# Staging buffers and load order of the convolution phase rearranged, tap loading regrouped, and the gate bias sum moved to GpSimd

A Trainium2 kernel in raw Bass, reviewed for correctness before it was run.

## The reference

~~~python
import numpy as np
import jax
import jax.numpy as jnp
def _softmax(x, axis=-1):
    return jax.nn.softmax(x, axis=axis)
def _gelu(x):
    return jax.nn.gelu(x, approximate=True)
def _silu(x):
    return jax.nn.silu(x)
def _sigmoid(x):
    return jax.nn.sigmoid(x)
def _layernorm(x, axis=-1, eps=1e-05):
    m = jnp.mean(x, axis=axis, keepdims=True)
    v = jnp.var(x, axis=axis, keepdims=True)
    return (x - m) / jnp.sqrt(v + eps)
def _scatter_add(tgt, idx, src, axis=0):
    return tgt.at[idx].add(src)
def _segment_sum(src, seg, n):
    return jax.ops.segment_sum(src, seg, n)
kernel_name = 'mk_cond_resid_d2_seqx_r4_56b5e0'
def setup_inputs(seed: int=0):
    np.random.seed(seed)
    _w = jnp.asarray
    def _rec_inputs():
        import jax
        import jax.numpy as jnp
        _rk = jax.random.key(seed)
        x = -0.000125 + 0.9999 * jax.random.normal(jax.random.fold_in(_rk, 1), (128, 64, 512), jnp.float32)
        _lenS = 64 - jax.random.randint(jax.random.fold_in(_rk, 7), (128,), 0, max(1, 64 // 4) + 1, jnp.int32)
        _lenS2 = 64 - jax.random.randint(jax.random.fold_in(_rk, 8), (128,), 0, max(1, 64 // 4) + 1, jnp.int32)
        cond_2048 = 0.000782532 + 0.100527 * jax.random.normal(jax.random.fold_in(_rk, 11), (128, 512), jnp.float32)
        return (x, cond_2048)
    x, cond_2048 = _rec_inputs()
    def _L0_cond_setup():
        import jax, jax.numpy as jnp
        import numpy as np
        key = jax.random.key(seed)
        k1, k2, k3 = jax.random.split(key, 3)
        B, L, D, K = (4, 1024, 512, 4)
        x = jax.random.normal(k1, (B, L, D), dtype=jnp.float32)
        w = jax.random.normal(k2, (K, 1, D), dtype=jnp.float32) * 0.1
        b = jax.random.normal(k3, (D,), dtype=jnp.float32) * 0.1
        return {'x': x, 'w': w, 'b': b}
    _L0_cond_all = _L0_cond_setup()
    _L0_cond_in = {k: v for k, v in _L0_cond_all.items() if k in ('b',)}
    del _L0_cond_all
    def _L1_cond_setup():
        import jax, jax.numpy as jnp
        import numpy as np
        B, T, D = (16, 128, 512)
        key = jax.random.key(seed)
        k0, k1, k2, k3 = jax.random.split(key, 4)
        scale = 1.0 / np.sqrt(D)
        return {'initial_state': jax.random.normal(k0, (B, D), jnp.float32), 'inputs': jax.random.normal(k1, (B, T, D), jnp.float32), 'W_ih': jax.random.normal(k2, (D, 3 * D), jnp.float32) * scale, 'W_hh': jax.random.normal(k3, (D, 3 * D), jnp.float32) * scale, 'b_ih': jnp.zeros((3 * D,), jnp.float32), 'b_hh': jnp.zeros((3 * D,), jnp.float32)}
    _L1_cond_all = _L1_cond_setup()
    _L1_cond_in = {k: v for k, v in _L1_cond_all.items() if k in ('W_ih', 'W_hh', 'b_ih', 'b_hh')}
    del _L1_cond_all
    return {'x': x, 'cond_2048': cond_2048, 'L0_cond_b': _L0_cond_in['b'], 'L1_cond_W_ih': _L1_cond_in['W_ih'], 'L1_cond_W_hh': _L1_cond_in['W_hh'], 'L1_cond_b_ih': _L1_cond_in['b_ih'], 'L1_cond_b_hh': _L1_cond_in['b_hh']}
def reference(x, cond_2048, L0_cond_b, L1_cond_W_ih, L1_cond_W_hh, L1_cond_b_ih, L1_cond_b_hh):
    import jax
    import jax.numpy as jnp
    def _L0_cond_ref(x, w, b):
        import jax, jax.numpy as jnp
        import numpy as np
        K = w.shape[0]
        D = x.shape[-1]
        y = jax.lax.conv_general_dilated(x, w, window_strides=(1,), padding=[(K - 1, 0)], feature_group_count=D, dimension_numbers=('NWC', 'WIO', 'NWC'))
        return y + b
    def _L1_cond_ref(initial_state, inputs, W_ih, W_hh, b_ih, b_hh):
        import jax, jax.numpy as jnp
        import numpy as np
        B, T, D = (16, 128, 512)
        def cell(h, x):
            gi = x @ W_ih + b_ih
            gh = h @ W_hh + b_hh
            i_r, i_z, i_n = jnp.split(gi, 3, axis=-1)
            h_r, h_z, h_n = jnp.split(gh, 3, axis=-1)
            r = jax.nn.sigmoid(i_r + h_r)
            z = jax.nn.sigmoid(i_z + h_z)
            n = jnp.tanh(i_n + r * h_n)
            h_new = (1.0 - z) * n + z * h
            return (h_new, h_new)
        xs = jnp.swapaxes(inputs, 0, 1)
        _, hs = jax.lax.scan(cell, initial_state, xs)
        return jnp.swapaxes(hs, 0, 1)
    x = x + _L0_cond_ref(x, cond_2048[:, None, :], L0_cond_b)
    x = x + _L1_cond_ref(cond_2048, x, L1_cond_W_ih, L1_cond_W_hh, L1_cond_b_ih, L1_cond_b_hh)
    return x
_drawn_inputs = setup_inputs
def setup_inputs(seed=0):
    import zlib
    import numpy as np
    out = dict(_drawn_inputs(seed))
    spreads = {'L1_cond_b_ih': (0.0, 0.1), 'L1_cond_b_hh': (0.0, 0.272)}
    factors = {}
    for name, (base, spread) in spreads.items():
        noise = np.random.default_rng([zlib.crc32(name.encode()), seed]).standard_normal(out[name].shape)
        drawn = base * np.exp(spread * noise) if base else spread * noise
        out[name] = jnp.asarray(drawn.astype(out[name].dtype))
    for name, factor in factors.items():
        out[name] = (out[name] * factor).astype(out[name].dtype)
    return out
~~~

## The kernel before

This version passed the check below.

~~~python
from contextlib import ExitStack
import concourse.bass as bass
from concourse import mybir
P = 128
F32 = mybir.dt.float32
F32R = mybir.dt.float32r
ALU = mybir.AluOpType
ACT = mybir.ActivationFunctionType
KW = 4
RING = 4
SLICE = 32
PIECE = 8
BANK = 512
def conv_residual_gru(
    nc: bass.Bass,
    x: bass.AP,
    taps: bass.AP,
    conv_b: bass.AP,
    w_ih: bass.AP,
    w_hh: bass.AP,
    b_ih: bass.AP,
    b_hh: bass.AP,
    out: bass.AP,
):
    B, T, D = x.shape
    K = taps.shape[0]
    NG = w_ih.shape[1]
    assert B == P and 2 * T == P and NG == 3 * D and D == 4 * P == BANK and K >= T and taps.shape[1] == D
    KB = D // P
    CH = D // (2 * P)
    GROUPS = P // SLICE
    PIECES = SLICE // PIECE
    NPIECE = CH * GROUPS * PIECES
    QUAD = 32
    QUADS = P // QUAD
    BPAIRS = BANK // P
    NBANK = CH * P // BPAIRS
    PBANKS = PIECE // BPAIRS
    STRIPS = P // SLICE
    def x_strip(k, q):
        c, g = k // 2, k % 2 * 2 + q // 2
        return c * 2 * P + q % 2 * P + g * SLICE
    R, Z, N = 0, D, 2 * D
    GROUP_BANKS = NBANK // (CH * GROUPS)
    GCOLS = T * 2 * SLICE
    xres = nc.dram_tensor("xres", [2, KB, B, T, 2 * SLICE], F32, kind="Internal").ap()
    top = [2048]
    def place(name, cols, dtype=F32, parts=P):
        t = nc.alloc_sbuf_tensor_at(name, [parts, cols], dtype, offset=top[0])
        top[0] += cols * KW
        return t
    x0_at = top[0]
    x_sb = [place(f"x_sb{c}", B * P) for c in range(CH)]
    x1_at = x0_at + B * P * KW
    toep1_at = top[0]
    top[0] += T * P * KW
    diag_at = top[0]
    diag = [place(f"diag{n}", PIECE * P) for n in range(2)]
    conv_bias = place("conv_bias", D)
    ident = place("ident", P + T)
    window_at = top[0]
    window = place("window", P + T, F32R)
    in_matrix = place("in_matrix", T)
    taps_at = top[0]
    taps_hi, taps_lo = (place(n, CH * P, F32R) for n in ("taps_hi", "taps_lo"))
    toep0_at = top[0]
    top[0] = toep1_at
    toep_span = place("toep_span", (toep0_at - toep1_at) // KW + T * P)
    to_toep0 = (toep0_at - toep1_at) // KW
    toep = [toep_span[:, to_toep0:to_toep0 + T * P], toep_span[:, 0:T * P]]
    stage_at = top[0]
    stages = [place("stage0", GCOLS)]
    assert top[0] <= nc.SBUF_PARTITION_SIZE_BYTES - 64
    QUARTER = B // 4
    assert QUARTER * P == GCOLS
    top[0] = x1_at + 2 * GCOLS * KW
    stages += [place(f"stage{n}", GCOLS) for n in (1, 2)]
    assert top[0] == toep1_at
    top[0] = x0_at
    kept = place("kept", GROUPS * GCOLS)
    top[0] = x0_at + (GROUPS - 1) * GCOLS * KW
    stages.append(place("stage3", GCOLS))
    STAGE_OF = (1, 2, 0, 3)
    assert top[0] <= x1_at
    top[0] = stage_at
    taps_sb = place("taps_sb", CH * P)
    taps_plus = place("taps_plus", CH * P)
    lag0_row = place("lag0_row", 1)
    top[0] = taps_at
    h = place("h", D)
    assert top[0] <= toep0_at
    top[0] = x0_at
    x_quads = [place(f"x_quads{n}", D) for n in range(RING)]
    xT = place("xT", D)
    assert top[0] <= x0_at + GCOLS * KW
    top[0] = window_at
    x0_stored = place("x0_stored", D // 2)
    assert top[0] <= taps_at
    top[0] = toep0_at
    raw = [place(f"w_{name}_raw", KB * NG) for name in ("ih", "hh")]
    assert top[0] <= stage_at + GCOLS * KW
    top[0] = x1_at
    hi, lo = [], []
    for name in ("ih", "hh"):
        hi.append(place(f"w_{name}_hi", KB * NG, F32R))
        lo.append(place(f"w_{name}_lo", KB * NG, F32R))
    assert top[0] <= diag_at
    top[0] = diag_at
    hT_hi, hT_lo, xT_hi, xT_lo = (place(n, D, F32R) for n in ("hT_hi", "hT_lo", "xT_hi", "xT_lo"))
    x0_kept = place("x0_kept", D // 2)
    assert top[0] <= diag_at + (2 * PIECE * P + D) * KW
    top[0] = toep0_at
    xt = [place(f"xt{n}", D) for n in range(RING)]
    bias_ih, bias_hh = place("bias_ih", NG), place("bias_hh", NG)
    assert top[0] <= toep0_at + KB * NG * KW
    out_t = [place(f"out_t{n}", D) for n in range(RING)]
    pre_r, pre_z, r, z, n_gate = (place(n, D) for n in ("pre_r", "pre_z", "r", "z", "n_gate"))
    new_h, new_x, reset_h, pre_n = (place(n, D) for n in ("new_h", "new_x", "reset_h", "pre_n"))
    h_less_n = place("h_less_n", D)
    assert top[0] <= stage_at + GCOLS * KW
    def stage(g):
        if g >= GROUPS:
            return kept[:, (g - GROUPS) * GCOLS:(g - GROUPS + 1) * GCOLS]
        return stages[STAGE_OF[g]][:, :]
    ctx = ExitStack()
    with ctx:
        bank = [ctx.enter_context(nc.psum_tensor(f"bank{n}", [P, BANK], F32)) for n in range(8)]
        ps_r, ps_z, ps_in, ps_hn, ps_xT, ps_hT = bank[:6]
        def sem(name):
            return ctx.enter_context(nc.semaphore(name))
        taps_loaded = sem("taps_loaded")
        lag0_row_set = sem("lag0_row_set")
        taps_plus_ready = sem("taps_plus_ready")
        taps_hi_ready = sem("taps_hi_ready")
        taps_lo_ready = sem("taps_lo_ready")
        window_ready = sem("window_ready")
        in_matrix_set = sem("in_matrix_set")
        x_loaded = [sem(f"x_loaded{c}") for c in range(CH)]
        shift_done = sem("shift_done")
        toep_even_ready = sem("toep_even_ready")
        toep_odd_ready = sem("toep_odd_ready")
        bias_loaded = sem("bias_loaded")
        diag_zeroed = sem("diag_zeroed")
        ident_set = sem("ident_set")
        diag_ready = sem("diag_ready")
        conv_done = sem("conv_done")
        stage_ready = sem("stage_ready")
        xres_stored = [sem(f"xres_stored{g}") for g in range(CH * GROUPS)]
        early_stored = sem("early_stored")
        raw_loaded = [sem(f"raw_loaded_{name}") for name in ("ih", "hh")]
        w_hi_ready = sem("w_hi_ready")
        w_lo_ready = sem("w_lo_ready")
        h0_loaded = sem("h0_loaded")
        x0_stored_loaded = sem("x0_stored_loaded")
        x0_kept_ready = sem("x0_kept_ready")
        gate_bias_loaded = sem("gate_bias_loaded")
        bias_rz_ready = sem("bias_rz_ready")
        xt_loaded = [sem(f"xt_loaded{n}") for n in range(RING)]
        x_quads_loaded = [sem(f"x_quads_loaded{n}") for n in range(RING)]
        xT0_done = sem("xT0_done")
        xT_ready = sem("xT_ready")
        xT_hi_ready = sem("xT_hi_ready")
        xT_lo_ready = sem("xT_lo_ready")
        hT_done = sem("hT_done")
        hT_hi_ready = sem("hT_hi_ready")
        hT_lo_ready = sem("hT_lo_ready")
        gi_done = sem("gi_done")
        gh_r_done = sem("gh_r_done")
        gh_n_done = sem("gh_n_done")
        gh_z_done = sem("gh_z_done")
        new_x_ready = sem("new_x_ready")
        pre_r_ready = sem("pre_r_ready")
        r_ready = sem("r_ready")
        new_h_ready = sem("new_h_ready")
        reset_h_ready = sem("reset_h_ready")
        pre_n_ready = sem("pre_n_ready")
        n_ready = sem("n_ready")
        h_less_n_ready = sem("h_less_n_ready")
        pre_z_ready = sem("pre_z_ready")
        z_ready = sem("z_ready")
        z_part_ready = sem("z_part_ready")
        h_ready = sem("h_ready")
        out_ready = sem("out_ready")
        out_stored = [sem(f"out_stored{n}") for n in range(RING)]
        ROUNDS = T // RING
        assert T % RING == 0 and ROUNDS >= 3
        def rounds(eng, first, body):
            if first:
                for u in range(RING):
                    body(0, u)
            with eng.Fori(1 if first else 0, ROUNDS - 1) as i:
                for u in range(RING):
                    body(i, u)
            for u in range(RING):
                body(ROUNDS - 1, u)
        def last(i, u):
            return not isinstance(i, bass.RuntimeValue) and i == ROUNDS - 1 and u == RING - 1
        def split_order(which):
            parts = [(k, g) for k in range(KB) for g in (R, Z, N)] if which == 0 else \
                    [(k, g) for g in (R, N, Z) for k in range(KB)]
            return [slice(k * NG + g, k * NG + g + D) for k, g in parts]
        block = ctx.enter_context(nc.Block())
        def to_toeplitz(copy, u):
            first = toep_span[:, u * P:(u + 1) * P]
            both = bass.AP(first.tensor, first.offset, [first.ap[0], [to_toep0, CH], [1, P]])
            return copy(both, bank[u % 8][:, 0:CH * P].rearrange("p (c i) -> p c i", c=CH), in_matrix[:, u:u + 1])
        def load_taps(eng, c):
            for half in range(2):
                ch = (2 * c + half) * P
                eng.dma_start(taps_sb[half * T:(half + 1) * T, (1 - c) * P:(2 - c) * P],
                              taps[K - T:K, ch:ch + P]).then_inc(taps_loaded, 16)
        @block.sync
        def _(sp):
            def load_x(c, b0, b1):
                for half in range(2):
                    ch = (2 * c + half) * P
                    sp.dma_start(
                        x_sb[c][half * T:(half + 1) * T, b0 * P:b1 * P].rearrange("s (b i) -> s b i", i=P),
                        x[b0:b1, :, ch:ch + P].rearrange("b s i -> s b i"),
                    ).then_inc(x_loaded[c], 16)
            def store_group(g):
                sp.wait_ge(stage_ready, (g + 1) * GROUP_BANKS)
                sp.dma_start(xres[g % 2, g // 2].rearrange("b u e -> b (u e)"), stage(g)).then_inc(xres_stored[g], 16)
            load_taps(sp, 0)
            load_x(0, 0, B)
            load_x(1, 0, 2 * QUARTER)
            store_group(0)
            store_group(1)
            sp.wait_ge(xres_stored[0], 16)
            load_x(1, 2 * QUARTER, 3 * QUARTER)
            sp.wait_ge(xres_stored[1], 16)
            load_x(1, 3 * QUARTER, B)
            store_group(2)
            store_group(3)
            def store_times(g, u0, u1, done):
                columns = slice(u0 * 2 * SLICE, u1 * 2 * SLICE)
                sp.dma_start(xres[g % 2, g // 2, :, u0:u1, :].rearrange("b u e -> b (u e)"),
                             stage(g)[:, columns]).then_inc(done, 16)
            store_group(GROUPS)
            sp.wait_ge(diag_ready, NPIECE // CH)
            sp.wait_ge(xres_stored[2], 16)
            for which, w in enumerate((w_ih, w_hh)):
                for k in range(KB):
                    for q in range(STRIPS):
                        row = k * P + q * SLICE if which else x_strip(k, q)
                        sp.dma_start(raw[which][q * SLICE:(q + 1) * SLICE, k * NG:(k + 1) * NG],
                                     w[row:row + SLICE, :]).then_inc(raw_loaded[which], 16)
            def load_xt(u, back):
                for g in range(2):
                    sp.dma_start(
                        xt[u][:, :].rearrange("b (k g e) -> b g k e", k=KB, g=2)[:, g],
                        xres[g, :, :, bass.ds(back, 1), :].rearrange("k b o e -> b k (o e)"),
                    ).then_inc(xt_loaded[u], 16)
            def load_x_quads(u, back):
                for q in range(QUADS):
                    g, e = q // 2, q % 2 * SLICE
                    sp.dma_start(
                        x_quads[u][q * QUAD:(q + 1) * QUAD, :].rearrange("p (w a) -> p w a", a=SLICE),
                        xres[g, :, :, bass.ds(back, 1), e:e + SLICE].rearrange("k (Q p) o a -> p (k Q) (o a)", Q=QUADS),
                    ).then_inc(x_quads_loaded[u], 16)
            sp.dma_start(h[:, :], taps).then_inc(h0_loaded, 16)
            sp.wait_ge(xres_stored[3], 16)
            for g in range(2):
                sp.dma_start(x0_stored[:, :].rearrange("b (k g e) -> b g k e", g=2, e=2 * SLICE)[:, g],
                             xres[g, 0:KB // CH, :, T - 1, :].rearrange("k b e -> b k e")).then_inc(x0_stored_loaded, 16)
            late_groups = range(GROUPS + 1, CH * GROUPS)
            sp.wait_ge(stage_ready, NBANK)
            for g in late_groups:
                store_times(g, T - RING, T, early_stored)
            sp.wait_ge(early_stored, 16 * len(late_groups))
            sp.wait_ge(xres_stored[GROUPS], 16)
            sp.wait_ge(x0_kept_ready, 1)
            load_x_quads(1, T - 2)
            sp.wait_ge(w_lo_ready, KB * 3)
            for b, bias in ((b_ih, bias_ih), (b_hh, bias_hh)):
                sp.dma_start(bias[:, :], b.partition_broadcast(P)).then_inc(gate_bias_loaded, 16)
            load_xt(0, T - 1)
            load_x_quads(2, T - 3)
            load_xt(1, T - 2)
            load_x_quads(3, T - 4)
            for t in (2, 3):
                load_xt(t, T - 1 - t)
            for g in late_groups:
                store_times(g, 0, T - RING, xres_stored[g])
            for g in late_groups:
                sp.wait_ge(xres_stored[g], 16)
            def step(i, u):
                sp.wait_ge(out_ready, i * RING + u + 1)
                t = i * RING + u
                sp.dma_start(out[:, bass.ds(t, 1), :].rearrange("b o d -> b (o d)"),
                             out_t[u][:, :]).then_inc(out_stored[u], 16)
                if isinstance(i, bass.RuntimeValue) or i < ROUNDS - 1:
                    load_xt(u, T - 1 - RING - u - i * RING)
                    load_x_quads(u, T - 1 - RING - u - i * RING)
            rounds(sp, False, step)
            for u in range(RING):
                sp.wait_ge(out_stored[u], 16 * ROUNDS)
        @block.gpsimd
        def _(pool):
            def ones_where(out, base, pattern):
                return nc.gpsimd.affine_select(out=out, in_=out, compare_op=ALU.not_equal, fill=1.0, base=base,
                                               pattern=pattern, channel_multiplier=1)
            nc.gpsimd.memset(lag0_row[:, :], 0.0).then_inc(lag0_row_set, 1)
            for n in range(2):
                pool.wait_ge(lag0_row_set, n + 1)
                ones_where(lag0_row[:, :], 1 - (n + 1) * T, [[0, 1]]).then_inc(lag0_row_set, 1)
            nc.gpsimd.memset(ident[:, :], 0.0).then_inc(ident_set, 1)
            pool.wait_ge(ident_set, 1)
            ones_where(ident[:, :], 0, [[-1, P + T]]).then_inc(ident_set, 1)
            nc.gpsimd.memset(in_matrix[:, :], 1.0).then_inc(in_matrix_set, 1)
            pool.wait_ge(in_matrix_set, 1)
            nc.gpsimd.affine_select(out=in_matrix[0:T, :], in_=in_matrix[0:T, :], compare_op=ALU.is_ge, fill=0.0,
                                    base=T - 1, pattern=[[-1, T]], channel_multiplier=-1).then_inc(in_matrix_set, 1)
            pool.wait_ge(in_matrix_set, 2)
            for n in range(2):
                nc.gpsimd.memset(diag[n][:, :], 0.0).then_inc(diag_zeroed, 1)
        @block.scalar
        def _(act):
            load_taps(act, 1)
            act.dma_start(conv_bias[:, :], conv_b.partition_broadcast(P)).then_inc(bias_loaded, 16)
            act.wait_ge(ident_set, 2)
            nc.scalar.activation(window[:, :], ident[:, :], ACT.Copy).then_inc(window_ready, 1)
            act.wait_ge(taps_plus_ready, 1)
            nc.scalar.activation(taps_hi[:, :], taps_plus[:, :], ACT.Copy).then_inc(taps_hi_ready, 1)
            act.wait_ge(in_matrix_set, 2)
            for u in range(0, T, 2):
                act.wait_ge(shift_done, u + 1)
                to_toeplitz(lambda o, i, m: nc.scalar.activation(o, i, ACT.Identity, scale=m),
                            u).then_inc(toep_even_ready, 1)
            act.wait_ge(diag_zeroed, 2)
            for p in range(NPIECE):
                c, i0 = p // (NPIECE // CH), p % (NPIECE // CH) * PIECE
                if p == 0:
                    act.wait_ge(toep_even_ready, T // 2)
                    act.wait_ge(toep_odd_ready, T // 2)
                if p >= 2:
                    act.wait_ge(conv_done, (p - 1) * PBANKS)
                for half in range(2):
                    rows = slice(half * T, (half + 1) * T)
                    m = nc.scalar.activation(
                        diag[p % 2][rows, :].rearrange("s (i h u) -> s i h u", i=PIECE, h=2)[:, :, half, :],
                        toep[c][rows].rearrange("s (u i) -> s i u", u=T)[:, i0:i0 + PIECE, :], ACT.Copy)
                m.then_inc(diag_ready, 1)
            act.wait_ge(conv_done, NBANK)
            for which in range(2):
                act.wait_ge(raw_loaded[which], 16 * KB * STRIPS)
                for n, cols in enumerate(split_order(which)):
                    nc.scalar.activation(hi[which][:, cols], raw[which][:, cols], ACT.Copy).then_inc(w_hi_ready, 1)
                    if which == 0 and n == 2:
                        act.wait_ge(xT0_done, 1)
                        nc.scalar.activation(xT_hi[:, :], ps_xT[:, :], ACT.Copy).then_inc(xT_hi_ready, 1)
                        act.wait_ge(hT_done, 1)
                        nc.scalar.activation(hT_hi[:, :], ps_hT[:, :], ACT.Copy).then_inc(hT_hi_ready, 1)
            def step(i, u):
                t = i * RING + u
                act.wait_ge(pre_r_ready, t + 1)
                nc.scalar.activation(r[:, :], pre_r[:, :], ACT.Sigmoid).then_inc(r_ready, 1)
                if not last(i, u):
                    act.wait_ge(xT_ready, t + 1)
                    nc.scalar.activation(xT_hi[:, :], xT[:, :], ACT.Copy).then_inc(xT_hi_ready, 1)
                act.wait_ge(pre_n_ready, t + 1)
                nc.scalar.activation(n_gate[:, :], pre_n[:, :], ACT.Tanh).then_inc(n_ready, 1)
                act.wait_ge(pre_z_ready, t + 1)
                nc.scalar.activation(z[:, :], pre_z[:, :], ACT.Sigmoid).then_inc(z_ready, 1)
                if not last(i, u):
                    act.wait_ge(hT_done, t + 2)
                    nc.scalar.activation(hT_hi[:, :], ps_hT[:, :], ACT.Copy).then_inc(hT_hi_ready, 1)
            rounds(act, False, step)
        @block.vector
        def _(dve):
            dve.wait_ge(taps_loaded, 16 * 2 * CH)
            dve.wait_ge(lag0_row_set, 3)
            nc.vector.tensor_scalar(taps_plus[:, :], taps_sb[:, :], lag0_row[:, 0:1], None,
                                    ALU.add).then_inc(taps_plus_ready, 1)
            dve.wait_ge(taps_hi_ready, 1)
            nc.vector.tensor_tensor(taps_lo[:, :], taps_plus[:, :], taps_hi[:, :].bitcast(F32),
                                    ALU.subtract).then_inc(taps_lo_ready, 1)
            dve.wait_ge(in_matrix_set, 2)
            for u in range(1, T, 2):
                dve.wait_ge(shift_done, u + 1)
                to_toeplitz(lambda o, i, m: nc.vector.tensor_scalar(o, i, m, None, ALU.mult),
                            u).then_inc(toep_odd_ready, 1)
            dve.wait_ge(bias_loaded, 16)
            def low_part(lo_out, full, hi_in, hi_ready, lo_ready, count):
                dve.wait_ge(hi_ready, count)
                nc.vector.tensor_tensor(lo_out[:, :], full[:, :], hi_in[:, :].bitcast(F32),
                                        ALU.subtract).then_inc(lo_ready, 1)
            for m in range(NBANK):
                g, i0 = m // GROUP_BANKS, m % GROUP_BANKS * BPAIRS
                c = g // GROUPS
                dve.wait_ge(conv_done, m + 1)
                if i0 == 0 and g == GROUPS - 1:
                    dve.wait_ge(conv_done, (g + 1) * GROUP_BANKS)
                if i0 == 0 and g == CH * GROUPS - 1:
                    dve.wait_ge(xres_stored[GROUPS - 1], 16)
                i1 = (g % GROUPS) * SLICE + i0
                bias = conv_bias[:, c * 2 * P:(c + 1) * 2 * P].rearrange("b (h i) -> b i h", h=2)
                nc.vector.tensor_tensor(
                    stage(g).rearrange("b (u h i) -> b i h u", h=2, i=SLICE)[:, i0:i0 + BPAIRS],
                    bank[m % 8][:, :].rearrange("b (i h u) -> b i h u", i=BPAIRS, h=2),
                    bias[:, i1:i1 + BPAIRS, :].unsqueeze(3).to_broadcast([P, BPAIRS, 2, T]),
                    ALU.add,
                ).then_inc(stage_ready, 1)
            dve.wait_ge(stage_ready, NBANK)
            nc.vector.tensor_copy(
                x0_kept[:, :].rearrange("b (g e) -> b g e", g=GROUPS),
                kept[:, :].rearrange("b (g u e) -> b g u e", g=GROUPS, u=T)[:, :, T - 1, :],
            ).then_inc(x0_kept_ready, 1)
            for which in range(2):
                for n, cols in enumerate(split_order(which)):
                    dve.wait_ge(w_hi_ready, which * KB * 3 + n + 1)
                    nc.vector.tensor_tensor(lo[which][:, cols], raw[which][:, cols], hi[which][:, cols].bitcast(F32),
                                            ALU.subtract).then_inc(w_lo_ready, 1)
                    if which == 0 and n == 2:
                        low_part(xT_lo, ps_xT, xT_hi, xT_hi_ready, xT_lo_ready, 1)
                    if which == 0 and n == 5:
                        low_part(hT_lo, ps_hT, hT_hi, hT_hi_ready, hT_lo_ready, 1)
            dve.wait_ge(gate_bias_loaded, 32)
            nc.vector.tensor_tensor(bias_ih[:, 0:N], bias_ih[:, 0:N], bias_hh[:, 0:N],
                                    ALU.add).then_inc(bias_rz_ready, 1)
            dve.wait_ge(bias_rz_ready, 1)
            def step(i, u):
                t = i * RING + u
                dve.wait_ge(gi_done, t + 1)
                nc.vector.tensor_tensor(new_x[:, :], ps_in[:, :], bias_ih[:, N:NG], ALU.add).then_inc(new_x_ready, 1)
                if not last(i, u):
                    nxt = (u + 1) % RING
                    dve.wait_ge(x_quads_loaded[nxt], 16 * QUADS * (i + 1))
                    dve.wait_ge(xT_lo_ready, t + 1)
                    nc.vector.transpose(xT[:, :], x_quads[nxt][:, :]).then_inc(xT_ready, 1)
                dve.wait_ge(gh_r_done, t + 1)
                nc.vector.tensor_tensor(pre_r[:, :], ps_r[:, :], bias_ih[:, R:R + D], ALU.add).then_inc(pre_r_ready, 1)
                if not last(i, u):
                    low_part(xT_lo, xT, xT_hi, xT_hi_ready, xT_lo_ready, t + 2)
                dve.wait_ge(gh_n_done, t + 1)
                nc.vector.tensor_tensor(new_h[:, :], ps_hn[:, :], bias_hh[:, N:NG], ALU.add).then_inc(new_h_ready, 1)
                dve.wait_ge(new_h_ready, t + 1)
                dve.wait_ge(r_ready, t + 1)
                nc.vector.tensor_tensor(reset_h[:, :], new_h[:, :], r[:, :], ALU.mult).then_inc(reset_h_ready, 1)
                dve.wait_ge(reset_h_ready, t + 1)
                nc.vector.tensor_tensor(pre_n[:, :], reset_h[:, :], new_x[:, :], ALU.add).then_inc(pre_n_ready, 1)
                dve.wait_ge(n_ready, t + 1)
                nc.vector.tensor_tensor(h_less_n[:, :], h[:, :], n_gate[:, :],
                                        ALU.subtract).then_inc(h_less_n_ready, 1)
                dve.wait_ge(gh_z_done, t + 1)
                nc.vector.tensor_tensor(pre_z[:, :], ps_z[:, :], bias_ih[:, Z:Z + D], ALU.add).then_inc(pre_z_ready, 1)
                dve.wait_ge(h_less_n_ready, t + 1)
                dve.wait_ge(z_ready, t + 1)
                nc.vector.tensor_tensor(h_less_n[:, :], z[:, :], h_less_n[:, :], ALU.mult).then_inc(z_part_ready, 1)
                dve.wait_ge(z_part_ready, t + 1)
                nc.vector.tensor_tensor(h[:, :], n_gate[:, :], h_less_n[:, :], ALU.add).then_inc(h_ready, 1)
                dve.wait_ge(h_ready, t + 1)
                dve.wait_ge(xt_loaded[u], 32 * (i + 1))
                if isinstance(i, bass.RuntimeValue) or i > 0:
                    dve.wait_ge(out_stored[u], 16 * i)
                for c in range(CH):
                    m = nc.vector.tensor_tensor(
                        out_t[u][:, c * 2 * P:(c + 1) * 2 * P].rearrange("b (h g i) -> b h g i", h=2, g=GROUPS),
                        xt[u][:, c * 2 * P:(c + 1) * 2 * P].rearrange("b (g h i) -> b h g i", h=2, g=GROUPS),
                        h[:, c * 2 * P:(c + 1) * 2 * P].rearrange("b (h g i) -> b h g i", h=2, g=GROUPS),
                        ALU.add)
                m.then_inc(out_ready, 1)
                if not last(i, u):
                    low_part(hT_lo, ps_hT, hT_hi, hT_hi_ready, hT_lo_ready, t + 2)
            dve.wait_ge(h0_loaded, 16)
            rounds(dve, True, step)
        @block.tensor
        def _(pe):
            pe.wait_ge(window_ready, 1)
            pe.wait_ge(taps_lo_ready, 1)
            for u in range(T):
                if u >= 8:
                    pe.wait_ge(toep_odd_ready if u % 2 else toep_even_ready, (u - 8) // 2 + 1)
                for part in (taps_hi, taps_lo):
                    mm = nc.tensor.matmul(bank[u % 8][:, 0:CH * P], window[:, u:u + P], part[:, :],
                                          start=part is taps_hi, stop=part is taps_lo)
                mm.then_inc(shift_done, 1)
            pe.wait_ge(toep_even_ready, T // 2)
            pe.wait_ge(toep_odd_ready, T // 2)
            for p in range(NPIECE):
                c, i0 = p // (NPIECE // CH), p % (NPIECE // CH) * PIECE
                if i0 == 0:
                    pe.wait_ge(x_loaded[c], 16 * 6 if c else 16 * 2)
                pe.wait_ge(diag_ready, p + 1)
                for j in range(PIECE):
                    m = (p * PIECE + j) // BPAIRS
                    if j % BPAIRS == 0 and m >= 8:
                        pe.wait_ge(stage_ready, m - 7)
                    mm = nc.tensor.matmul(
                        bank[m % 8][:, j % BPAIRS * P:(j % BPAIRS + 1) * P],
                        x_sb[c][:, :].rearrange("s (b i) -> s i b", b=B)[:, i0 + j, :],
                        diag[p % 2][:, j * P:(j + 1) * P], start=True, stop=True)
                    if j % BPAIRS == BPAIRS - 1:
                        mm.then_inc(conv_done, 1)
            def transpose(psum, done, block_of):
                for k in range(KB):
                    mm = nc.tensor.transpose(psum[:, k * P:(k + 1) * P], block_of(k), ident[:, 0:P])
                mm.then_inc(done, 1)
            def h_block(k):
                return h[:, k * P:(k + 1) * P]
            def block_product(psum, part_hi, part_lo, which, gate, k, start, stop):
                rows = slice(k * P, (k + 1) * P)
                cols = slice(k * NG + gate, k * NG + gate + D)
                for n, (a, w) in enumerate(((part_hi, hi), (part_hi, lo), (part_lo, hi))):
                    mm = nc.tensor.matmul(psum[:, :], a[:, rows], w[which][:, cols],
                                          start=start and n == 0, stop=stop and n == 2)
                return mm
            def product(psum, part_hi, part_lo, which, gate, start, stop):
                for k in range(KB):
                    mm = block_product(psum, part_hi, part_lo, which, gate, k,
                                       start and k == 0, stop and k == KB - 1)
                return mm
            def x_product(psum, gate, stop):
                return product(psum, xT_hi, xT_lo, 0, gate, True, stop)
            def h_product(psum, gate, start):
                return product(psum, hT_hi, hT_lo, 1, gate, start, True)
            pe.wait_ge(ident_set, 2)
            pe.wait_ge(h0_loaded, 16)
            pe.wait_ge(stage_ready, NBANK - 2)
            transpose(ps_hT, hT_done, h_block)
            pe.wait_ge(stage_ready, NBANK)
            pe.wait_ge(x0_stored_loaded, 32)
            pe.wait_ge(x0_kept_ready, 1)
            transpose(ps_xT, xT0_done,
                      lambda k: (x0_stored, x0_kept)[k // 2][:, k % 2 * P:(k % 2 + 1) * P])
            pe.wait_ge(xT_lo_ready, 1)
            for k in range(KB):
                pe.wait_ge(w_lo_ready, 3 * (k + 1))
                for psum, gate, stop in ((ps_r, R, False), (ps_z, Z, False), (ps_in, N, True)):
                    mm = block_product(psum, xT_hi, xT_lo, 0, gate, k, k == 0, stop and k == KB - 1)
            mm.then_inc(gi_done, 1)
            def weights_ready(i, u, gate):
                if not isinstance(i, bass.RuntimeValue) and i == 0 and u == 0:
                    pe.wait_ge(w_lo_ready, KB * (3 + (R, N, Z).index(gate) + 1))
            def step(i, u):
                t = i * RING + u
                pe.wait_ge(hT_lo_ready, t + 1)
                weights_ready(i, u, R)
                h_product(ps_r, R, False).then_inc(gh_r_done, 1)
                weights_ready(i, u, N)
                h_product(ps_hn, N, True).then_inc(gh_n_done, 1)
                weights_ready(i, u, Z)
                h_product(ps_z, Z, False).then_inc(gh_z_done, 1)
                if not last(i, u):
                    pe.wait_ge(xT_lo_ready, t + 2)
                    pe.wait_ge(pre_r_ready, t + 1)
                    x_product(ps_r, R, False)
                    pe.wait_ge(new_x_ready, t + 1)
                    x_product(ps_in, N, True)
                    pe.wait_ge(h_ready, t + 1)
                    transpose(ps_hT, hT_done, h_block)
                    pe.wait_ge(pre_z_ready, t + 1)
                    x_product(ps_z, Z, False).then_inc(gi_done, 1)
            rounds(pe, True, step)
_INS = ["x", "cond_2048", "L0_cond_b", "L1_cond_W_ih", "L1_cond_W_hh", "L1_cond_b_ih", "L1_cond_b_hh"]
_OUTS = [((128, 64, 512), "float32")]
def kernel(**inputs):
    import numpy as _np
    import concourse.bacc as _bacc
    from concourse import mybir as _mybir
    from concourse.bass_utils import run_bass_kernel_spmd as _run
    nc = _bacc.Bacc("TRN2", target_bir_lowering=False, num_devices=1, dynamic_dma_scratch_size=1024)
    arrays, args = {}, []
    for name in _INS:
        a = _np.ascontiguousarray(inputs[name])
        arrays[f"in_{name}_dram"] = a
        args.append(nc.dram_tensor(f"in_{name}_dram", a.shape, _mybir.dt.from_np(a.dtype), kind="ExternalInput").ap())
    for i, (shape, dtype) in enumerate(_OUTS):
        dt = _mybir.dt.from_np(_np.dtype(dtype))
        args.append(nc.dram_tensor(f"out_{i}_dram", shape, dt, kind="ExternalOutput").ap())
    conv_residual_gru(nc, *args)
    r = _run(nc, [arrays], core_ids=[0])
    return r.results[0]["out_0_dram"]
~~~

## The change

The change shortens the start-up of a fused causal convolution, residual and GRU kernel. Group 0 is staged outside `x_sb[1]`, so three quarters of that buffer can load at once, and the last quarter follows in two halves as group 1 drains. Taps arrive in one DMA per partition half, and `w_hh` is queued behind the loads needed earlier. `b_ih` gets a home in the dead `x_sb[0]` area so it can load early, and GpSimd forms the r/z bias sum in its own tile, off VectorE's path.

~~~diff
--- before.py
+++ after.py
@@ -72,16 +72,16 @@
     stages = [place("stage0", GCOLS)]
     assert top[0] <= nc.SBUF_PARTITION_SIZE_BYTES - 64
     QUARTER = B // 4
     assert QUARTER * P == GCOLS
-    top[0] = x1_at + 2 * GCOLS * KW
-    stages += [place(f"stage{n}", GCOLS) for n in (1, 2)]
+    top[0] = x1_at + 3 * GCOLS * KW
+    stages.append(place("stage1", GCOLS))
     assert top[0] == toep1_at
     top[0] = x0_at
     kept = place("kept", GROUPS * GCOLS)
     top[0] = x0_at + (GROUPS - 1) * GCOLS * KW
-    stages.append(place("stage3", GCOLS))
-    STAGE_OF = (1, 2, 0, 3)
+    stages.append(place("stage2", GCOLS))
+    STAGE_OF = (0, 1, 0, 2)
     assert top[0] <= x1_at
     top[0] = stage_at
     taps_sb = place("taps_sb", CH * P)
     taps_plus = place("taps_plus", CH * P)
@@ -91,8 +91,9 @@
     assert top[0] <= toep0_at
     top[0] = x0_at
     x_quads = [place(f"x_quads{n}", D) for n in range(RING)]
     xT = place("xT", D)
+    bias_ih = place("bias_ih", NG)
     assert top[0] <= x0_at + GCOLS * KW
     top[0] = window_at
     x0_stored = place("x0_stored", D // 2)
     assert top[0] <= taps_at
@@ -110,9 +111,9 @@
     x0_kept = place("x0_kept", D // 2)
     assert top[0] <= diag_at + (2 * PIECE * P + D) * KW
     top[0] = toep0_at
     xt = [place(f"xt{n}", D) for n in range(RING)]
-    bias_ih, bias_hh = place("bias_ih", NG), place("bias_hh", NG)
+    bias_hh, bias_rz = place("bias_hh", NG), place("bias_rz", N)
     assert top[0] <= toep0_at + KB * NG * KW
     out_t = [place(f"out_t{n}", D) for n in range(RING)]
     pre_r, pre_z, r, z, n_gate = (place(n, D) for n in ("pre_r", "pre_z", "r", "z", "n_gate"))
     new_h, new_x, reset_h, pre_n = (place(n, D) for n in ("new_h", "new_x", "reset_h", "pre_n"))
@@ -145,16 +146,18 @@
         diag_ready = sem("diag_ready")
         conv_done = sem("conv_done")
         stage_ready = sem("stage_ready")
         xres_stored = [sem(f"xres_stored{g}") for g in range(CH * GROUPS)]
+        group1_stored = [sem(f"group1_stored{n}") for n in range(2)]
         early_stored = sem("early_stored")
         raw_loaded = [sem(f"raw_loaded_{name}") for name in ("ih", "hh")]
         w_hi_ready = sem("w_hi_ready")
         w_lo_ready = sem("w_lo_ready")
         h0_loaded = sem("h0_loaded")
         x0_stored_loaded = sem("x0_stored_loaded")
         x0_kept_ready = sem("x0_kept_ready")
-        gate_bias_loaded = sem("gate_bias_loaded")
+        bias_ih_loaded = sem("bias_ih_loaded")
+        bias_hh_loaded = sem("bias_hh_loaded")
         bias_rz_ready = sem("bias_rz_ready")
         xt_loaded = [sem(f"xt_loaded{n}") for n in range(RING)]
         x_quads_loaded = [sem(f"x_quads_loaded{n}") for n in range(RING)]
         xT0_done = sem("xT0_done")
@@ -203,13 +206,12 @@
         def to_toeplitz(copy, u):
             first = toep_span[:, u * P:(u + 1) * P]
             both = bass.AP(first.tensor, first.offset, [first.ap[0], [to_toep0, CH], [1, P]])
             return copy(both, bank[u % 8][:, 0:CH * P].rearrange("p (c i) -> p c i", c=CH), in_matrix[:, u:u + 1])
-        def load_taps(eng, c):
-            for half in range(2):
-                ch = (2 * c + half) * P
-                eng.dma_start(taps_sb[half * T:(half + 1) * T, (1 - c) * P:(2 - c) * P],
-                              taps[K - T:K, ch:ch + P]).then_inc(taps_loaded, 16)
+        def load_taps(eng, half):
+            for_both = taps[K - T:K, :].rearrange("s (c h i) -> s h c i", c=CH, h=2)[:, half]
+            eng.dma_start(taps_sb[half * T:(half + 1) * T, :].rearrange("s (c i) -> s c i", c=CH),
+                          for_both).then_inc(taps_loaded, 16)
         @block.sync
         def _(sp):
             def load_x(c, b0, b1):
                 for half in range(2):
@@ -220,32 +222,33 @@
                     ).then_inc(x_loaded[c], 16)
             def store_group(g):
                 sp.wait_ge(stage_ready, (g + 1) * GROUP_BANKS)
                 sp.dma_start(xres[g % 2, g // 2].rearrange("b u e -> b (u e)"), stage(g)).then_inc(xres_stored[g], 16)
-            load_taps(sp, 0)
-            load_x(0, 0, B)
-            load_x(1, 0, 2 * QUARTER)
-            store_group(0)
-            store_group(1)
-            sp.wait_ge(xres_stored[0], 16)
-            load_x(1, 2 * QUARTER, 3 * QUARTER)
-            sp.wait_ge(xres_stored[1], 16)
-            load_x(1, 3 * QUARTER, B)
-            store_group(2)
-            store_group(3)
             def store_times(g, u0, u1, done):
                 columns = slice(u0 * 2 * SLICE, u1 * 2 * SLICE)
                 sp.dma_start(xres[g % 2, g // 2, :, u0:u1, :].rearrange("b u e -> b (u e)"),
                              stage(g)[:, columns]).then_inc(done, 16)
-            store_group(GROUPS)
+            load_taps(sp, 0)
+            load_x(0, 0, B)
+            load_x(1, 0, 3 * QUARTER)
+            store_group(0)
+            sp.wait_ge(stage_ready, 2 * GROUP_BANKS)
+            for n in range(2):
+                store_times(1, n * T // 2, (n + 1) * T // 2, group1_stored[n])
+            for n in range(2):
+                sp.wait_ge(group1_stored[n], 16)
+                load_x(1, 3 * QUARTER + n * QUARTER // 2, 3 * QUARTER + (n + 1) * QUARTER // 2)
+            store_group(2)
+            store_group(3)
             sp.wait_ge(diag_ready, NPIECE // CH)
             sp.wait_ge(xres_stored[2], 16)
-            for which, w in enumerate((w_ih, w_hh)):
+            def load_weights(which, w):
                 for k in range(KB):
                     for q in range(STRIPS):
                         row = k * P + q * SLICE if which else x_strip(k, q)
                         sp.dma_start(raw[which][q * SLICE:(q + 1) * SLICE, k * NG:(k + 1) * NG],
                                      w[row:row + SLICE, :]).then_inc(raw_loaded[which], 16)
+            load_weights(0, w_ih)
             def load_xt(u, back):
                 for g in range(2):
                     sp.dma_start(
                         xt[u][:, :].rearrange("b (k g e) -> b g k e", k=KB, g=2)[:, g],
@@ -262,19 +265,21 @@
             sp.wait_ge(xres_stored[3], 16)
             for g in range(2):
                 sp.dma_start(x0_stored[:, :].rearrange("b (k g e) -> b g k e", g=2, e=2 * SLICE)[:, g],
                              xres[g, 0:KB // CH, :, T - 1, :].rearrange("k b e -> b k e")).then_inc(x0_stored_loaded, 16)
+            store_group(GROUPS)
+            load_weights(1, w_hh)
+            sp.wait_ge(xres_stored[GROUPS], 16)
+            sp.wait_ge(x0_kept_ready, 1)
+            sp.dma_start(bias_ih[:, :], b_ih.partition_broadcast(P)).then_inc(bias_ih_loaded, 16)
             late_groups = range(GROUPS + 1, CH * GROUPS)
             sp.wait_ge(stage_ready, NBANK)
             for g in late_groups:
                 store_times(g, T - RING, T, early_stored)
             sp.wait_ge(early_stored, 16 * len(late_groups))
-            sp.wait_ge(xres_stored[GROUPS], 16)
-            sp.wait_ge(x0_kept_ready, 1)
             load_x_quads(1, T - 2)
             sp.wait_ge(w_lo_ready, KB * 3)
-            for b, bias in ((b_ih, bias_ih), (b_hh, bias_hh)):
-                sp.dma_start(bias[:, :], b.partition_broadcast(P)).then_inc(gate_bias_loaded, 16)
+            sp.dma_start(bias_hh[:, :], b_hh.partition_broadcast(P)).then_inc(bias_hh_loaded, 16)
             load_xt(0, T - 1)
             load_x_quads(2, T - 3)
             load_xt(1, T - 2)
             load_x_quads(3, T - 4)
@@ -313,15 +318,18 @@
                                     base=T - 1, pattern=[[-1, T]], channel_multiplier=-1).then_inc(in_matrix_set, 1)
             pool.wait_ge(in_matrix_set, 2)
             for n in range(2):
                 nc.gpsimd.memset(diag[n][:, :], 0.0).then_inc(diag_zeroed, 1)
+            pool.wait_ge(bias_ih_loaded, 16)
+            pool.wait_ge(bias_hh_loaded, 16)
+            nc.gpsimd.tensor_tensor(bias_rz[:, :], bias_ih[:, 0:N], bias_hh[:, 0:N], ALU.add).then_inc(bias_rz_ready, 1)
         @block.scalar
         def _(act):
             load_taps(act, 1)
             act.dma_start(conv_bias[:, :], conv_b.partition_broadcast(P)).then_inc(bias_loaded, 16)
             act.wait_ge(ident_set, 2)
             nc.scalar.activation(window[:, :], ident[:, :], ACT.Copy).then_inc(window_ready, 1)
-            act.wait_ge(taps_plus_ready, 1)
+            act.wait_ge(taps_plus_ready, CH)
             nc.scalar.activation(taps_hi[:, :], taps_plus[:, :], ACT.Copy).then_inc(taps_hi_ready, 1)
             act.wait_ge(in_matrix_set, 2)
             for u in range(0, T, 2):
                 act.wait_ge(shift_done, u + 1)
@@ -367,12 +375,13 @@
                     nc.scalar.activation(hT_hi[:, :], ps_hT[:, :], ACT.Copy).then_inc(hT_hi_ready, 1)
             rounds(act, False, step)
         @block.vector
         def _(dve):
-            dve.wait_ge(taps_loaded, 16 * 2 * CH)
+            dve.wait_ge(taps_loaded, 16 * 2)
             dve.wait_ge(lag0_row_set, 3)
-            nc.vector.tensor_scalar(taps_plus[:, :], taps_sb[:, :], lag0_row[:, 0:1], None,
-                                    ALU.add).then_inc(taps_plus_ready, 1)
+            for c in range(CH):
+                nc.vector.tensor_scalar(taps_plus[:, (1 - c) * P:(2 - c) * P], taps_sb[:, c * P:(c + 1) * P],
+                                        lag0_row[:, 0:1], None, ALU.add).then_inc(taps_plus_ready, 1)
             dve.wait_ge(taps_hi_ready, 1)
             nc.vector.tensor_tensor(taps_lo[:, :], taps_plus[:, :], taps_hi[:, :].bitcast(F32),
                                     ALU.subtract).then_inc(taps_lo_ready, 1)
             dve.wait_ge(in_matrix_set, 2)
@@ -388,8 +397,10 @@
             for m in range(NBANK):
                 g, i0 = m // GROUP_BANKS, m % GROUP_BANKS * BPAIRS
                 c = g // GROUPS
                 dve.wait_ge(conv_done, m + 1)
+                if i0 == 0 and g == 2:
+                    dve.wait_ge(xres_stored[0], 16)
                 if i0 == 0 and g == GROUPS - 1:
                     dve.wait_ge(conv_done, (g + 1) * GROUP_BANKS)
                 if i0 == 0 and g == CH * GROUPS - 1:
                     dve.wait_ge(xres_stored[GROUPS - 1], 16)
@@ -414,12 +425,8 @@
                     if which == 0 and n == 2:
                         low_part(xT_lo, ps_xT, xT_hi, xT_hi_ready, xT_lo_ready, 1)
                     if which == 0 and n == 5:
                         low_part(hT_lo, ps_hT, hT_hi, hT_hi_ready, hT_lo_ready, 1)
-            dve.wait_ge(gate_bias_loaded, 32)
-            nc.vector.tensor_tensor(bias_ih[:, 0:N], bias_ih[:, 0:N], bias_hh[:, 0:N],
-                                    ALU.add).then_inc(bias_rz_ready, 1)
-            dve.wait_ge(bias_rz_ready, 1)
             def step(i, u):
                 t = i * RING + u
                 dve.wait_ge(gi_done, t + 1)
                 nc.vector.tensor_tensor(new_x[:, :], ps_in[:, :], bias_ih[:, N:NG], ALU.add).then_inc(new_x_ready, 1)
@@ -427,10 +434,12 @@
                     nxt = (u + 1) % RING
                     dve.wait_ge(x_quads_loaded[nxt], 16 * QUADS * (i + 1))
                     dve.wait_ge(xT_lo_ready, t + 1)
                     nc.vector.transpose(xT[:, :], x_quads[nxt][:, :]).then_inc(xT_ready, 1)
+                if not isinstance(i, bass.RuntimeValue) and i == 0 and u == 0:
+                    dve.wait_ge(bias_rz_ready, 1)
                 dve.wait_ge(gh_r_done, t + 1)
-                nc.vector.tensor_tensor(pre_r[:, :], ps_r[:, :], bias_ih[:, R:R + D], ALU.add).then_inc(pre_r_ready, 1)
+                nc.vector.tensor_tensor(pre_r[:, :], ps_r[:, :], bias_rz[:, R:R + D], ALU.add).then_inc(pre_r_ready, 1)
                 if not last(i, u):
                     low_part(xT_lo, xT, xT_hi, xT_hi_ready, xT_lo_ready, t + 2)
                 dve.wait_ge(gh_n_done, t + 1)
                 nc.vector.tensor_tensor(new_h[:, :], ps_hn[:, :], bias_hh[:, N:NG], ALU.add).then_inc(new_h_ready, 1)
@@ -442,9 +451,9 @@
                 dve.wait_ge(n_ready, t + 1)
                 nc.vector.tensor_tensor(h_less_n[:, :], h[:, :], n_gate[:, :],
                                         ALU.subtract).then_inc(h_less_n_ready, 1)
                 dve.wait_ge(gh_z_done, t + 1)
-                nc.vector.tensor_tensor(pre_z[:, :], ps_z[:, :], bias_ih[:, Z:Z + D], ALU.add).then_inc(pre_z_ready, 1)
+                nc.vector.tensor_tensor(pre_z[:, :], ps_z[:, :], bias_rz[:, Z:Z + D], ALU.add).then_inc(pre_z_ready, 1)
                 dve.wait_ge(h_less_n_ready, t + 1)
                 dve.wait_ge(z_ready, t + 1)
                 nc.vector.tensor_tensor(h_less_n[:, :], z[:, :], h_less_n[:, :], ALU.mult).then_inc(z_part_ready, 1)
                 dve.wait_ge(z_part_ready, t + 1)
@@ -462,8 +471,10 @@
                 m.then_inc(out_ready, 1)
                 if not last(i, u):
                     low_part(hT_lo, ps_hT, hT_hi, hT_hi_ready, hT_lo_ready, t + 2)
             dve.wait_ge(h0_loaded, 16)
+            dve.wait_ge(bias_ih_loaded, 16)
+            dve.wait_ge(w_lo_ready, 2 * KB * 3)
             rounds(dve, True, step)
         @block.tensor
         def _(pe):
             pe.wait_ge(window_ready, 1)
@@ -479,9 +490,9 @@
             pe.wait_ge(toep_odd_ready, T // 2)
             for p in range(NPIECE):
                 c, i0 = p // (NPIECE // CH), p % (NPIECE // CH) * PIECE
                 if i0 == 0:
-                    pe.wait_ge(x_loaded[c], 16 * 6 if c else 16 * 2)
+                    pe.wait_ge(x_loaded[c], 16 * 2 * (3 if c else 1))
                 pe.wait_ge(diag_ready, p + 1)
                 for j in range(PIECE):
                     m = (p * PIECE + j) // BPAIRS
                     if j % BPAIRS == 0 and m >= 8:
~~~

## The check

The check is the build for the chip, then a run in the instruction-level simulator with its race detector on. The run must end, and the outputs must be finite and agree with the reference within bounds. The ways it can end:

A. it passes
B. a data race: two accesses to the same memory (SBUF, PSUM or DRAM) that nothing orders, a PSUM bank conflict among them
C. a semaphore race: a wait that different increments can meet, or an increment or clear that is not ordered with a wait and can change what the wait sees
D. deadlock or hang: instructions wait on each other for ever, whether the build finds the cycle, the simulator stops, or the run times out
E. NaN or inf turns up in an output or on the way
F. wrong values: finite, but they differ from the reference by more than the check allows
G. a read of memory that was never written or still holds another tile's data, or an access out of bounds
H. the build refuses the kernel: no space, an operand or instruction that the hardware rules do not allow, or a check of the builder such as low-precision accumulation
I. the chip stops the program with an error

## The review, before the run

**stage0, now used by groups 0 and 2.** It starts at byte 212736, over `taps_sb`, `taps_plus` and `lag0_row`. Group 0's first write waits on `conv_done`. PE reaches that only after `pe.wait_ge(taps_lo_ready, 1)`, so every tap read is over. Group 2 overwrites group 0 behind `dve.wait_ge(xres_stored[0], 16)` at m = 16. `raw[1]` (204544–229120) overwrites stage0 only after SP has waited on `xres_stored[2]`. Safe.

**stage1 inside `x_sb[1]`.** It sits at `x1_at + 3 * GCOLS * KW`, which is batches 96–127. The early load covers batches 0–95. Store half n covers columns 2048n to 2048n+2047, or 8192 bytes. That is exactly the 16 batches that `load_x` then fills after `group1_stored[n]`. The halves are disjoint and each has its own semaphore. `x_loaded[1]` receives 2 + 2 + 2 DMAs = 96, and PE waits for 16·2·3 = 96. `x_loaded[0]` is 32 against 32.

**stage2.** It is the last quarter of `x_sb[0]`, the same bytes as `kept[3]`. Group 3 waits for `conv_done` 32, the end of chunk 0. Group 7 waits for `xres_stored[3]`. Both waits are kept.

**Scratch reads of group 0 and group 1.** SP no longer waits on `xres_stored[0]`, which is a doubtful place. VectorE waits on it before group 2, and SP waits for `stage_ready` 24 in `store_group(2)`, so the order holds transitively before any read of `xres`. `xres_stored[1]` is now never incremented, but nothing waits on it. Both group 1 halves are awaited by SP.

**Taps.** Columns c·P of `taps_sb` hold channels (2c+half)·P. The two `tensor_scalar` calls swap the chunks into `(1 - c) * P`, so `taps_plus` keeps its old layout. Counts are `taps_loaded` 32 against `16 * 2`, and `taps_plus_ready` 2 against `CH`.

**bias_ih.** It occupies x0_at+10240 to x0_at+16384, ending exactly at the asserted limit and wholly inside `kept[0]`. Its tail covers the T-1 slice that `x0_kept` reads. SP waits on both `xres_stored[GROUPS]` and `x0_kept_ready` before the load. `x_quads` and `xT` end before it. VectorE waits on `bias_ih_loaded` before the first step.

**bias_hh and bias_rz.** They lie at 188160–194304 and 194304–198400, inside `raw[0]`. The `bias_hh` load follows `sp.wait_ge(w_lo_ready, KB * 3)`. GpSimd waits for `bias_hh_loaded` before it writes `bias_rz`, so ACT and VectorE have finished with `raw[0]`. VectorE's `new_h` reads `bias_hh` with no direct wait, but `bias_rz_ready` covers it through GpSimd. The wait sits in the first unrolled step (i == 0, u == 0), ahead of both `bias_rz` reads. GpSimd touches SBUF only, and all three operands are fp32 with 1024 columns.

**Step temporaries.** `out_t` now starts at 198400 and the last temporary ends at 227072, below 229120. They overwrite parts of `raw[0]` and all but the tail of `raw[1]`. `dve.wait_ge(w_lo_ready, 2 * KB * 3)` waits for 24, the exact total, so ACT's and VectorE's reads are finished before `new_x` is written.

**Deadlock.**
- Group 2 needs store 0, which SP issues on `stage_ready` 8. PE reaches m = 31 on `stage_ready` 24, so group 3's wait for `conv_done` 32 can be met.
- `x0_stored` needs only groups 0–3, and `w_hh`, queued on SP behind `store_group(GROUPS)`, needs `stage_ready` 40 and the stores of groups 2 and 3.
- GpSimd's sum needs the ih split, which does not depend on `bias_rz`. No cycle was found.

**Unchanged and safe.** PSUM banks, accumulation flags, ring semaphores and loop counts are untouched. The numerics are the same sum `b_ih + b_hh` in fp32.

The place that deserves the least trust is the set of orders that now hold only transitively: `xres_stored[0]` through VectorE, and `bias_hh_loaded` through GpSimd. Both chains close with real waits.

A 90%, B 4%, C 1%, D 1%, E 0.5%, F 1%, G 1%, H 1%, I 0.5%.

Forecast: A

## The result

The version passed the check.

## An earlier try

An earlier version of this change failed with a data race:

~~~text
RaceCondition: Single-core race (core 0)
WRITE(new_x_102) without proper synchronization with prior op READ(w_hh_raw_76) which is DVE instruction #125, but this WRITE is only synchronized with DVE instructions through #114.
Prior Instruction I-939 : DVE TensorTensor wait:S[w_hi_ready]>=23 out=[dt.float32r@w_hh_lo_80_set+3584:[[6144, 128], [1, 512]]] in=[dt.float32@w_hh_raw_76_set+3584:[[6144, 128], [1, 512]], dt.float32@w_hh_hi_79_set+3584:[[6144, 128], [1, 512]]] op=AluOpType.subtract  update:S[w_lo_ready]++1
Current Instruction I-945 : DVE TensorTensor wait:S[gi_done]>=1 out=[dt.float32@new_x_102_set:[[512, 128], [1, 512]]] in=[dt.float32@bank2_set:[[512, 128], [1, 512]], dt.float32@bias_ih_73_set+1024:[[1536, 128], [1, 512]]] op=AluOpType.add  update:S[new_x_ready]++1
~~~

From that version to this one:

~~~diff
--- before.py
+++ after.py
@@ -112,10 +112,9 @@
     assert top[0] <= diag_at + (2 * PIECE * P + D) * KW
     top[0] = toep0_at
     xt = [place(f"xt{n}", D) for n in range(RING)]
-    bias_hh = place("bias_hh", NG)
+    bias_hh, bias_rz = place("bias_hh", NG), place("bias_rz", N)
     assert top[0] <= toep0_at + KB * NG * KW
     out_t = [place(f"out_t{n}", D) for n in range(RING)]
-    bias_rz = place("bias_rz", N)
     pre_r, pre_z, r, z, n_gate = (place(n, D) for n in ("pre_r", "pre_z", "r", "z", "n_gate"))
     new_h, new_x, reset_h, pre_n = (place(n, D) for n in ("new_h", "new_x", "reset_h", "pre_n"))
     h_less_n = place("h_less_n", D)
@@ -474,6 +473,7 @@
                     low_part(hT_lo, ps_hT, hT_hi, hT_hi_ready, hT_lo_ready, t + 2)
             dve.wait_ge(h0_loaded, 16)
             dve.wait_ge(bias_ih_loaded, 16)
+            dve.wait_ge(w_lo_ready, 2 * KB * 3)
             rounds(dve, True, step)
         @block.tensor
         def _(pe):
~~~

## Which parts matter

Each of these was run through the same check:

- the change without its part at lines 431 to 483 (from `dve.wait_ge(gh_r_done, t + 1)`) of the kernel before: failed with a data race ("RaceCondition: Single-core race (core 0) / READ(bias_ih_73) without proper synchronization with prior op WRITE(bias_ih_73) that updates bias_ih_loaded to 16, but this READ only waited on bias_ih_loaded >= 0. The prior op is SDMA packets on HWDGE queue of SP (qSPDynamicHW) engines 0,1,2,3,4,5,6,7,8,9,10,11,12,13,14,15 (#50 on engine 0). / Prior Instruction I-171 :  SP DMACopy wait:S[x0_kept_ready]>=1 out=[dt.float32@bias_ih_73_set:[[1536, 128], [1, 1536]]] in=[dt.float32@in_L1_cond_b_ih_dram_set:[[0, 128], [1, 1536]]] queue=qSPDynamicHW mode=Copy oob_is_e")

## Why

The version holds because the orders traced below, one of which the old kernel got as a side effect, are each backed by a wait.

**Step temporaries over `raw[1]`.** An earlier try decides this one. `toep0_at` is 179968, so `raw[1]` spans 204544 to 229120. `new_x` lies at 218880 to 220928, which is `raw[1]` column 3584: k = 2, gate Z. In `split_order(1)` that block is the eleventh, so its subtract waits for `w_hi_ready` 12 + 11 = 23, as the tool text prints.

The old kernel formed the bias sum on VectorE and then ran `dve.wait_ge(bias_rz_ready, 1)`. That wait on a later VectorE result also covered every subtract before it. Moving the sum to GpSimd removed that cover.

In the earlier try, the wait on the `new_x` instruction was `gi_done`, and the waits just before the loop, `h0_loaded` and `bias_ih_loaded`, do not depend on the `w_hh` split. PE reaches the `gi_done` increment after `pe.wait_ge(w_lo_ready, 3 * (k + 1))`, at most 12, the end of the `w_ih` split. The report agrees: #125 is the eleventh `w_hh` subtract, so #114 is the last `w_ih` one, and the write was "only synchronized with DVE instructions through #114".

The line `dve.wait_ge(w_lo_ready, 2 * KB * 3)` waits for all 24. Each subtract follows its ACT copy through `w_hi_ready`, so ACT's reads of the raw weights are covered too. It cannot hang on later work, because all 24 increments come earlier in VectorE's own code.

**`bias_ih`.** VectorE reads columns `N:NG` in its first `new_x`, before the wait on `bias_rz_ready`. The order comes from `dve.wait_ge(bias_ih_loaded, 16)`. The run without the part at lines 431 to 483 failed with "this READ only waited on bias_ih_loaded >= 0".

On the write side, the tile ends at `x0_at` + 16384 and shares 16128 to 16384 with the T-1 slice that `x0_kept` copies. `sp.wait_ge(x0_kept_ready, 1)` and `sp.wait_ge(xres_stored[GROUPS], 16)` stand before the load. Loading it before the copy would replace that slice (not run).

**`bias_rz`.** It now lies at 194304 to 198400, inside `raw[0]`. SP loads `bias_hh` only after `sp.wait_ge(w_lo_ready, KB * 3)`, and GpSimd waits on `bias_hh_loaded`, so the `w_ih` readers are done. In the earlier try it lay at 202496 to 206592, with 2048 bytes inside `raw[1]`. The same wait says nothing of the `w_hh` split, so that place looks unordered as well. The report shows only the `new_x` race, so this is inferred.

**Staging.** Groups 0 and 2 share `stage0`, and `dve.wait_ge(xres_stored[0], 16)` separates them. Without it, group 2 could overwrite bytes the store still reads (not run). Each half of group 1's store covers 8192 bytes, which are the 16 batches the matching `load_x` refills. Each half has its own semaphore in `group1_stored`. `x_loaded[1]` gets six DMAs, 96, against `16 * 2 * (3 if c else 1)`.

**Taps.** The load no longer swaps the chunks. The two `tensor_scalar` calls write `(1 - c) * P` from `c * P`, so `taps_plus` keeps its layout. ACT waits for `CH`; waiting for 1 would let it read an unfinished half (not run).

**What stays open.** The left-out part also removed the 24-count wait and the switch to `bias_rz`, so that run does not separate them. The staging, tap and load-order edits rest on the pass and on reading the code.

## On a chip

The pass does not say how much time the moved sum saves on a chip. The Trainium skill's page "SBUF — State Buffer" states that a VectorE instruction with two SBUF inputs and a GpSimd instruction that reads SBUF contend for a shared port pair, and that the second to issue blocks until the first finishes, so GpSimd's sum may still delay VectorE. No chip run is shown.

## The review in hindsight

The forecast was right. The deciding step was the paragraph on step temporaries. It placed them over `raw[1]`, quoted `dve.wait_ge(w_lo_ready, 2 * KB * 3)` and checked 24 as the exact total. That is the wait whose absence made the earlier try race. It also named the `bias_ih_loaded` wait before the first step, and the run with a part left out shows a race on that load.

One flaw concerns weight, not outcome. The review gave the least trust to orders that hold "only transitively". It passed over what the change took away: the old `dve.wait_ge(bias_rz_ready, 1)` had been VectorE's wait on itself, covering all the raw-weight reads. Comparing the deleted lines with the reused bytes would have put the `new_x` write over `raw[1]` at the top of the list and shown why the old kernel did without such a wait.

## What to carry to other kernels

When an instruction moves to another engine, list everything its old completion wait ordered, including earlier reads on its own engine, and find a new wait for each. VectorE's program order did not count as order here: the detector reported a VectorE write over bytes that an earlier VectorE instruction read. When one load is split into two semaphores, check that every reader waits on the one that covers its bytes, directly or through another engine that has waited on it. Where a buffer is laid over a dead one, work out the byte ranges and name, for each range, the last reader on every engine and every DMA that touches it.
